# A change to a kernel

A Trainium2 kernel in raw Bass. Each change is traced through the code before it is run; then its result is given, and at the end why.

## The inputs

From the reference program:

~~~python
kernel_name = 'mk_adj_ffn_d1_adj_256_64fb1c'
~~~

The reference program's inputs, by name, type and shape:

~~~text
x: float32 [8, 2048, 256]
adj: int32 [8, 2048, 2048]
L0_gnn_W: float32 [512, 256]
L0_gnn_b: float32 [256]
L0_ffn_W_fx: float32 [512, 256]
L0_ffn_b_fx: float32 [512]
L0_ffn_W_x: float32 [512, 256]
L0_ffn_b_x: float32 [512]
L0_ffn_W_slice: float32 [64, 64]
L0_ffn_b_slice: float32 [64]
L0_ffn_temperature: float32 [1, 8, 1, 1]
L0_ffn_hy_in_w: float32 [1168, 512]
L0_ffn_hy_conv_w: float32 [640, 3]
L0_ffn_hy_conv_b: float32 [640]
L0_ffn_hy_dt_bias: float32 [8]
L0_ffn_hy_A_log: float32 [8]
L0_ffn_hy_D: float32 [8]
L0_ffn_hy_fcD_w: float32 [8, 512]
L0_ffn_hy_norm_w: float32 [512]
L0_ffn_hy_out_w: float32 [512, 512]
L0_ffn_out_w: float32 [256, 512]
L0_ffn_out_b: float32 [256]
~~~

## The kernel

This version passes the check below. Parts that the changes do not touch are left out, as marked.

~~~python
from contextlib import ExitStack
import concourse.bass as bass
from concourse import mybir
F32 = mybir.dt.float32
BF16 = mybir.dt.bfloat16
I32 = mybir.dt.int32
U32 = mybir.dt.uint32
ALU = mybir.AluOpType
ACT = mybir.ActivationFunctionType
AX_X = mybir.AxisListType.X
P = 128
B, N, C = 8, 2048, 256
# ... lines 13 to 17 left out
S = 25
TILES = N // P
PAIRS = TILES // 2
SEG = 8
NSEG = N // SEG
CAND = S + 1
TOP = 32
ROWS = N + 1
# ... lines 26 to 31 stand in the diff
            in_w_t, conv_w, conv_b, dt_bias, a_log, d_skip, fcd_t, norm_w, hyout_t, out_w_t, out_b, out):
    x_rows = x.rearrange("b n c -> (b n) c")
    out_rows = out.rearrange("b n c -> (b n) c")
    adj_rows = adj.rearrange("b n m -> (b n) m")
    tables = [nc.dram_tensor(f"normed_table{j}", (ROWS, C), F32, kind="Internal").ap() for j in range(2)]
    x2_rows = nc.dram_tensor("x2_rows", (B * N, C), F32, kind="Internal").ap()
    turned = nc.dram_tensor("turned_weights", (B * N, DI), F32, kind="Internal").ap()
    with ExitStack() as ctx:
        def sb(name, shape, dt=F32):
            return ctx.enter_context(nc.sbuf_tensor("sb_" + name, shape, dt))
        def sem(name):
            return ctx.enter_context(nc.semaphore(name))
# ... lines 44 to 47 left out
        eps_col = sb("eps_col", [P, 1])
        zeros = sb("zeros", [1, C])
# ... lines 50 to 57 left out
        wg = sb("gnn_w", [P, 4, C])
        wg_b = sb("gnn_b", [1, C])
# ... lines 60 to 77 left out
        w_out = sb("w_out", [P, 4, C])
        bout = sb("bout", [1, C])
        adj_t = sb("adj_t", [P, N], I32)
# ... lines 81 to 90 left out
        gathered = sb("gathered", [P, 2, S * C])
        agg = sb("agg", [P, C])
        agg_f = sb("agg_f", [P, C])
        x_t = sb("x_t", [P, 2, C])
        xn_t = sb("xn_t", [P, 2, C])
        h_t = sb("h_t", [P, 4, P])
        x2 = sb("x2", [P, 2, C])
        x2_back = sb("x2_back", [P, 2, C])
# ... lines 99 to 101 left out
        xn2 = sb("xn2", [P, 2, C])
# ... lines 103 to 112 left out
        out_t = sb("out_t", [P, 2, C])
        ln_x = sb("ln_x", [P, 2, C])
        ln_out = sb("ln_out", [P, 2, C])
# ... lines 116 to 140 left out
        y1 = u
        ss = sb("ss", [G, 1])
        rs = sb("rs", [G, 2])
        yg_t = u_t
        z_e, z_r, prod, bc_t, yg, ysq = (t[:, :] for t in (z_e, z_r, prod, bc_t, z_e, z_r))
# ... lines 146 to 151 stand in the diff
        swt_stored = [sem(f"swt_stored{s}") for s in range(2)]
        swcur_landed = [sem(f"swcur_landed{s}") for s in range(2)]
        x_landed = [sem(f"x_landed{s}") for s in range(2)]
        xn_landed = [sem(f"xn_landed{s}") for s in range(2)]
        lnx_landed = [sem(f"lnx_landed{s}") for s in range(2)]
        table_stored = [sem(f"table_stored{s}") for s in range(2)]
        zero_rows_stored = sem("zero_rows_stored")
        rows_gathered = [sem(f"rows_gathered{s}") for s in range(2)]
# ... lines 160 to 165 stand in the diff
        setup_psum = sem("setup_psum")
        setup_done = sem("setup_done")
        a_log_capped = sem("a_log_capped")
        neg_a_ready = sem("neg_a_ready")
        adj_used = sem("adj_used")
# ... lines 171 to 174 left out
        ln1_var_ready = sem("ln1_var_ready")
        ln1_rstd_ready = sem("ln1_rstd_ready")
        normed_ready = sem("normed_ready")
# ... lines 178 to 183 left out
        ln2_rstd_ready = sem("ln2_rstd_ready")
        x2_ready = sem("x2_ready")
        xn2_ready = sem("xn2_ready")
        xn2t_psum = sem("xn2t_psum")
        xn2t_ready = sem("xn2t_ready")
# ... lines 189 to 195 stand in the diff
        norm_used = sem("norm_used")
        exp_ready = sem("exp_ready")
        sw_ready = sem("sw_ready")
        swt_psum = sem("swt_psum")
        swt_kept = sem("swt_kept")
        swcur_free = sem("swcur_free")
        final_psum = sem("final_psum")
        out_ready = sem("out_ready")
# ... lines 204 to 208 left out
        ut_ready = sem("ut_ready")
        v_psum = sem("v_psum")
        zdt_psum = sem("zdt_psum")
        z_used = sem("z_used")
        scanned = sem("scanned")
# ... lines 214 to 220 stand in the diff
        decay_ready = sem("decay_ready")
        conv_psum = sem("conv_psum")
        conv_exp = sem("conv_exp")
        xbc_ready = sem("xbc_ready")
        spread_psum = sem("spread_psum")
# ... lines 226 to 241 left out
        def exists(m):
            return not isinstance(m, int) or 0 <= m < TOTAL
        def pairs(eng, b, start, pair, *flags):
            if start < PAIRS - 3:
                with eng.Fori(start, PAIRS - 2) as i:
# ... lines 247 to 249 left out
            pair(b, PAIRS - 2, 2, *flags)
            pair(b, PAIRS - 1, 0, *flags)
        def over_batches(eng, pair):
            pair(0, 0, 1, False, False)
            pairs(eng, 0, 1, pair, False, False)
            for i in range(MIX_PAIRS):
                pair(1, i, 1, False, True)
            pairs(eng, 1, MIX_PAIRS, pair, True, False)
            with eng.Fori(2, B - 1) as b:
                for i in range(MIX_PAIRS):
                    pair(b, i, 1, True, True)
                pairs(eng, b, MIX_PAIRS, pair, True, False)
            for i in range(PAIRS):
                pair(B - 1, i, 0, True, i < MIX_PAIRS)
        def over_batches_by_table(eng, pair):
            pair(0, 0, 1, False, 0)
            pairs(eng, 0, 1, pair, False, 0)
            with eng.Fori(0, MIX_PAIRS) as i:
                pair(1, i, 1, False, 1)
            pairs(eng, 1, MIX_PAIRS, pair, True, 1)
            with eng.Fori(0, (B - 4) // 2) as j:
                for own in range(2):
                    pairs(eng, 2 * j + 2 + own, 0, pair, True, own)
            pairs(eng, B - 2, 0, pair, True, 0)
            with eng.Fori(0, PAIRS - 3) as i:
# ... lines 275 to 303 stand in the diff
            sp.dma_start(rtemp[:, :], temperature.partition_broadcast(P)).then_inc(slices_landed, 16)
            for j in range(2):
                sp.dma_start(b_slice2[0:1, j * G:(j + 1) * G], b_slice).then_inc(slices_landed, 16)
            sp.dma_start(bx_col[:, :], b_x).then_inc(slices_landed, 16)
            chunks = "(m p) c -> p m c"
            for dst, src in (
# ... lines 310 to 323 left out
                (fcd[:, :, :], fcd_t.rearrange(chunks, p=P)),
                (normw[:, :], norm_w),
                (w_hyout[:, 0:2, :], hyout_t[0:2 * P].rearrange(chunks, p=P)),
                (w_hyout[:, 2:4, :], hyout_t[2 * P:].rearrange(chunks, p=P)),
                (w_out[:, :, :], out_w_t.rearrange(chunks, p=P)),
# ... lines 329 to 337 stand in the diff
                sp.dma_start(sw_cur[:, s, :], turned[bass.ds(m * P, P), :]).then_inc(swcur_landed[s], 16)
                sp.wait_ge(out_ready, m + 1)
                sp.wait_ge(x2_stored[s], 16 * loads + 16)
                sp.dma_start(x2_back[:, s, :], x2_rows[bass.ds(m * P, P), :]).then_inc(x2_landed[s], 16)
            def store_finished(m, s):
                sp.wait_ge(out_ready, m + 3)
                sp.dma_start(out_rows[bass.ds(m * P, P), :], out_t[:, s, :]).then_inc(out_stored[s], 16)
            def pair(b, i, prepare, finish, own):
                p = b * PAIRS + i
                for s in range(2):
                    n = 2 * p + s
                    sp.wait_ge(xn_free, n + 1)
                    sp.wait_ge(table_stored[s], 16 * (p + 2))
                    sp.dma_start(xn_t[:, s, :], tables[own][bass.ds((2 * i + s) * P, P), :]).then_inc(xn_landed[s], 16)
                    if exists(n + 1):
                        sp.wait_ge(x_free, n + 1)
                        sp.dma_start(x_t[:, 1 - s, :], x_rows[bass.ds((n + 1) * P, P), :]
                                     ).then_inc(x_landed[1 - s], 16)
                    for slot, q in to_normalise(p, s, prepare):
# ... lines 357 to 364 stand in the diff
                        sp.dma_start(tables[1 - own][bass.ds(row, P), :], ln_out[:, slot, :]
# ... lines 366 to 380 stand in the diff
            with sp.Fori(first // 2, TOTAL // 2 - 1) as q:
                for s in range(2):
                    load_to_finish(2 * q + 2 + s, s, q + 2)
                    store_finished(2 * q + s, s)
            for s in range(2):
                store_finished(TOTAL - 2 + s, s)
            for s in range(2):
                sp.wait_ge(out_stored[s], 16 * (TOTAL // 2 + 1))
                sp.wait_ge(table_stored[s], 16 * (TOTAL // 2 + 1))
                sp.wait_ge(swt_stored[s], 16 * (TOTAL // 2 + 1))
                sp.wait_ge(x2_stored[s], 16 * (TOTAL // 2 + 1))
            sp.wait_ge(zero_rows_stored, 32)
        @block.gpsimd
        def _(pool):
            steps = [0]
            def stepped(ins):
                steps[0] += 1
                ins.then_inc(const_step, 1)
            def wait_steps():
                pool.wait_ge(const_step, steps[0])
# ... lines 401 to 406 left out
            stepped(pool.memset(eps_col[:, :], LN_EPS))
# ... lines 408 to 430 left out
            diagonal(head_sel[32:64, :, G:P], 0, [[-1, H], [0, G]])
            diagonal(head_of_row[32:64, :], 0, [[-1, H]])
            wait_steps()
            for h in range(H):
                stepped(pool.tensor_tensor(delta[:, h, :], ident[:, 0:G], ident[:, G:P], ALU.add))
# ... lines 436 to 441 stand in the diff
                    n = 2 * p + s
                    pool.wait_ge(table_stored[0], 16 * (PAIRS * (b + 1) + 1))
                    pool.wait_ge(table_stored[1], 16 * (PAIRS * (b + 1) + 1))
                    pool.wait_ge(gather_free, n + 1)
                    pool.wait_ge(indices_ready, n + 1)
                    pool.sem_inc(gathers_begun, 1)
                    for k in range(S):
                        pool.indirect_dma_start(
                            out=gathered[:, s, k * C:(k + 1) * C], out_offset=None, in_=tables[own],
                            in_offset=bass.IndirectOffsetOnAxis(ap=indices[:, s, k:k + 1], axis=0),
# ... lines 452 to 454 left out
        def _(v):
            def ln1_stats(s, loads):
                v.wait_ge(lnx_landed[s], 16 * loads)
                v.bn_stats(stats1[:, s, :], ln_x[:, s, :])
                v.drain()
                v.bn_aggr(mv1[:, s, :], stats1[:, s, :]).then_inc(ln1_var_ready, 1)
            def make_keys(m):
                v.wait_ge(bits_psum, m + 1)
                v.scalar_tensor_tensor(out=keys[:, :], in0=bank[7][:, C:2 * C], scalar=0.0, in1=seg_base[:, :],
                                       op0=ALU.is_gt, op1=ALU.mult)
                v.drain()
                v.tensor_tensor(keys[:, :], keys[:, :], bank[7][:, C:2 * C], ALU.add).then_inc(keys_ready, 1)
            def top32(*jobs):
                for r in range(TOP // 8):
                    v.drain()
                    for best, values in jobs:
                        v.max(best[:, 8 * r:8 * r + 8], values)
                    if r < TOP // 8 - 1:
                        v.drain()
# ... lines 474 to 477 left out
            def unpack_segments():
                v.drain()
                v.tensor_copy(top_int[:, :], top_keys[:, :])
                v.drain()
# ... lines 482 to 484 left out
                v.drain()
                v.tensor_tensor(cand[:, :, :], top_base[:, 0:CAND].unsqueeze(2).to_broadcast([P, CAND, SEG]),
                                bit_index[:, :].unsqueeze(1).to_broadcast([P, CAND, SEG]), ALU.subtract)
                v.drain()
                v.scalar_tensor_tensor(out=cand[:, :, :].rearrange("p s e -> p (s e)"),
                                       in0=cand_bit[:, :, :].rearrange("p s e -> p (s e)"), scalar=0.0,
                                       in1=cand[:, :, :].rearrange("p s e -> p (s e)"),
                                       op0=ALU.is_gt, op1=ALU.mult)
            def table_indices(s):
                v.tensor_scalar(indices[:, s, 0:S], first[:, 0:S], -1.0, float(N), ALU.mult, ALU.add
                                ).then_inc(indices_ready, 1)
            def maximum_floor(s):
                v.tensor_scalar(floor[:, s:s + 1], first[:, S:S + 1], 0.0, -BIG, ALU.is_gt, ALU.mult)
# ... lines 498 to 503 left out
            v.drain()
            v.sem_inc(dve_consts, 1)
            v.sem_inc(gather_free, 2)
            v.sem_inc(x_free, 1)
            v.sem_inc(swt_kept, 2)
            v.sem_inc(out_ready, 2)
# ... lines 510 to 518 stand in the diff
                top32(by_segment)
                unpack_segments()
                if m < 3:
                    top32(by_column)
                if m < 2:
# ... lines 524 to 533 stand in the diff
            v.reciprocal(rtemp[:, :], rtemp[:, :])
            v.drain()
            for k in range(2):
                v.wait_ge(setup_psum, k + 1)
                v.tensor_tensor(wlog[:, k, :].rearrange("p (h g) -> p h g", h=H),
                                bank[3 + k][:, :].rearrange("p (h g) -> p h g", h=H),
                                rtemp[:, :].unsqueeze(2).to_broadcast([P, H, G]), ALU.mult)
            v.wait_ge(setup_psum, 3)
            v.tensor_tensor(blog[:, :].rearrange("p (h g) -> p h g", h=H),
                            bank[5][0:1, :].rearrange("p (h g) -> p h g", h=H),
                            rtemp[0:1, :].unsqueeze(2).to_broadcast([1, H, G]), ALU.mult)
            v.wait_ge(weights_landed, 16 * N_WEIGHTS)
            v.tensor_scalar(neg_a[:, :], neg_a[:, :], 88.0, None, ALU.min).then_inc(a_log_capped, 1)
            for k in range(4):
                v.tensor_scalar(w_hyout[:, k, :], w_hyout[:, k, :], normw[:, k:k + 1], None, ALU.mult)
            v.wait_ge(neg_a_ready, 1)
            v.tensor_scalar(neg_a[:, :], neg_a[:, :], -1.0, None, ALU.mult)
            v.drain()
            v.sem_inc(setup_done, 1)
            def finish_tile(m, s, q):
                v.wait_ge(x2_landed[s], 16 * (q + 1))
                v.wait_ge(out_stored[s], 16 * (q + 1))
                v.wait_ge(final_psum, m + 1)
                v.tensor_tensor(out_t[:, s, :], x2_back[:, s, :], bank[7][:, 0:C], ALU.add).then_inc(out_ready, 1)
            def head_maxima(m):
                v.wait_ge(logits_psum, m + 1)
                v.tensor_reduce(head_max[:, :], bank[5][:, :].rearrange("p (h g) -> p h g", h=H), AX_X, ALU.max)
                v.drain()
                v.tensor_scalar(head_neg[:, :], head_max[:, :], -1.0, None, ALU.mult).then_inc(max_ready, 1)
            def slice_weights(m):
                v.wait_ge(exp_ready, m + 1)
                v.reciprocal(head_rec[:, :], head_sum[:, :])
                v.drain()
                v.tensor_tensor(sw[:, :].rearrange("p (h g) -> p h g", h=H),
                                expo[:, :].rearrange("p (h g) -> p h g", h=H),
                                head_rec[:, :].unsqueeze(2).to_broadcast([P, H, G]), ALU.mult
# ... lines 570 to 573 left out
            def pair(b, i, prepare, finish, mixing):
                p = b * PAIRS + i
                for s in range(2):
                    n = 2 * p + s
                    v.wait_ge(rows_gathered[s], 16 * S * (p + 1))
                    if exists(n + 2):
                        table_indices(s)
                    v.tensor_reduce(agg[:, :], gathered[:, s, :].rearrange("p (k c) -> p c k", k=S), AX_X, ALU.max
                                    ).then_inc(gather_free, 1)
                    v.drain()
                    v.tensor_scalar(agg_f[:, :], agg[:, :], floor[:, s:s + 1], None, ALU.max).then_inc(agg_ready, 1)
                    if mixing:
                        mix_steps(b, i, s, 0)
                    if exists(n - 1):
                        head_maxima(n - 1)
                    for slot, q in to_normalise(p, s, prepare):
                        ln1_stats(slot, q + 1)
                    if exists(n + 4):
                        make_keys(n + 4)
                    if exists(n + 2):
                        maximum_floor(s)
                    if exists(n + 4):
                        top32(by_segment, by_column)
                    elif exists(n + 3):
                        top32(by_column)
                    if mixing:
                        mix_steps(b, i, s, 1)
                    if exists(n - 1):
                        slice_weights(n - 1)
                    v.wait_ge(x_landed[s], 16 * (p + 1))
                    v.wait_ge(x2_stored[s], 16 * (p + 1))
                    v.wait_ge(gnn_psum, n + 1)
                    v.scalar_tensor_tensor(out=x2[:, s, :], in0=bank[4][:, 0:C], scalar=0.0, in1=x_t[:, s, :],
                                           op0=ALU.max, op1=ALU.add).then_inc(x2_ready, 1)
                    v.drain()
                    v.bn_stats(stats2[:, :], x2[:, s, :]).then_inc(x_free, 1)
                    v.drain()
# ... lines 611 to 622 stand in the diff
                v.drain()
                v.memset(norm_sum[:, :], 0.0)
                v.wait_ge(sums_psum, done)
                v.tensor_copy(tok_sum[:, 1, :], bank[1][:, :]).then_inc(sums_copied, 1)
            def slice_tokens(done):
# ... lines 628 to 630 left out
                v.tensor_tensor(u[:, :].rearrange(by_head, h=H), bfx[:, :].rearrange(by_head, h=H),
                                bank[6][0:G, 0:H].unsqueeze(2).to_broadcast([G, H, HP]), ALU.mult)
                v.drain()
                v.reciprocal(rden[:, :], den[:, :])
                v.tensor_tensor(u[:, :], u[:, :], bank[2][0:G, :], ALU.add)
                v.drain()
                v.tensor_tensor(u[:, :].rearrange(by_head, h=H), u[:, :].rearrange(by_head, h=H),
                                rden[:, :].unsqueeze(2).to_broadcast([G, H, HP]), ALU.mult).then_inc(u_ready, 1)
            def conv_taps(done):
                v.wait_ge(v_psum, done)
                taps = conv_bc[:, :].rearrange("p (c k) -> p k c", k=K3)
                for k in range(K3):
                    v.tensor_tensor(v3[:, k, 0:DI], bank[2][0:G, :], taps[:, k, 0:DI], ALU.mult)
                    last = v.tensor_tensor(v3[:, k, DI:CONV], bank[6][0:G, 0:2 * NS], taps[:, k, DI:CONV], ALU.mult)
                last.then_inc(v3_ready, 1)
            def decays(done):
# ... lines 647 to 650 left out
                v.drain()
                v.tensor_copy(dt_blocks[0:32, 0:G], dt_v[0:32, :])
                v.tensor_copy(dt_blocks[32:64, G:P], dt_v[32:64, :])
                v.tensor_scalar(log_decay[:, :], dt_v[:, :], neg_a[:, 0:1], None, ALU.mult)
                v.reciprocal(z_r, z_r)
                v.drain()
                v.memset(log_decay[:, 0:1], -1e30).then_inc(log_decay_ready, 1)
                v.tensor_tensor(z_r, z_r, bank[2][0:G, :], ALU.mult).then_inc(z_used, 1)
            def conv_silu(done):
                v.wait_ge(conv_exp, done)
                v.tensor_scalar(xbc[:, :], xbc[:, :], 1.0, None, ALU.add)
                v.drain()
                v.reciprocal(xbc[:, :], xbc[:, :])
                v.drain()
                v.tensor_tensor(xbc[:, 0:DI], xbc[:, 0:DI], bank[2][:, :], ALU.mult)
                v.tensor_tensor(xbc[:, DI:CONV], xbc[:, DI:CONV], bank[6][:, 0:2 * NS], ALU.mult
                                ).then_inc(xbc_ready, 1)
            def scan_decays(done):
                v.wait_ge(spread_psum, done)
                v.tensor_tensor_scan(prod, bank[2][:, :], delta[:, :, :].rearrange("p h t -> p (h t)"),
                                     0.0, ALU.mult, ALU.add).then_inc(scanned, 1)
            def mixing_weights(done):
# ... lines 673 to 677 left out
                v.drain()
                v.tensor_tensor(prod3, prod3, gram[:, :].unsqueeze(1).to_broadcast([P, H, G]), ALU.mult)
                v.drain()
                v.tensor_tensor(w_mix[0:G, :, 1:G], prod3[0:G, :, 0:G - 1],
                                dt_col[0:G].unsqueeze(2).to_broadcast([G, H, G - 1]), ALU.mult)
                v.tensor_tensor(w_mix[G:P, :, 0:G - 1], prod3[G:P, :, G - 2::-1],
                                dt_col[G:P].unsqueeze(2).to_broadcast([G, H, G - 1]), ALU.mult
                                ).then_inc(wmix_ready, 1)
            def gate(done):
                v.wait_ge(y_psum, done)
                v.tensor_tensor(y1[:, :].rearrange("p (h c) -> p h c", h=H),
                                xbc[0:G, 0:DI].rearrange("p (h c) -> p h c", h=H),
                                bank[6][0:G, 400:400 + H].unsqueeze(2).to_broadcast([G, H, HP]), ALU.mult)
                v.drain()
                v.tensor_tensor(y1[:, :], y1[:, :], bank[2][0:G, :], ALU.add)
                v.drain()
                v.tensor_tensor(yg, y1[:, :], z_r, ALU.mult)
                v.drain()
                v.tensor_tensor_reduce(out=ysq, in0=yg, in1=yg, scale=1.0, scalar=0.0,
                                       op0=ALU.mult, op1=ALU.add, accum_out=ss[:, :]).then_inc(ss_ready, 1)
            def divide_by_root(done):
                v.wait_ge(rs_ready, done)
                v.tensor_scalar(yg, yg, rs[:, 1:2], None, ALU.mult).then_inc(yg_ready, 1)
# ... lines 701 to 705 left out
            def keep_mix(done):
                v.wait_ge(mix_psum, done)
                v.tensor_copy(mix[:, 2, :], bank[6][:, 0:C])
                v.wait_ge(mix3_psum, done)
                v.tensor_copy(mix[:, 3, :], bank[2][:, 0:C]).then_inc(mix_ready, 1)
            steps = {(1, 0): (copy_sums,), (1, 2): (slice_tokens,), (2, 2): (conv_taps,), (4, 0): (decays,),
                     (5, 0): (conv_silu,), (5, 2): (scan_decays,), (6, 1): (mixing_weights,), (7, 0): (gate,),
                     (7, 1): (divide_by_root,), (8, 1): (pair_outputs,), (9, 2): (keep_mix,)}
            def mix_steps(b, i, s, point):
                for step in steps.get((2 * i + s, point), ()):
                    step(b)
            over_batches(v, pair)
# ... lines 718 to 729 stand in the diff
        @block.scalar
        def _(act):
            def normalise(dst, src, mv, part, ready):
                nc.scalar.activation(part[:, 0:1], mv[:, 1:2], ACT.Ln, bias=eps_col[:, 0:1])
                nc.scalar.activation(part[:, 2:3], mv[:, 0:1], ACT.Copy, scale=-1.0)
                act.drain()
                nc.scalar.activation(part[:, 1:2], part[:, 0:1], ACT.Exp, scale=-0.5)
                act.drain()
                nc.scalar.activation(part[:, 3:4], part[:, 2:3], ACT.Identity, scale=part[:, 1:2])
                act.drain()
                nc.scalar.activation(dst, src, ACT.Identity, scale=part[:, 1:2], bias=part[:, 3:4]
                                     ).then_inc(ready, 1)
            def normalise1(m, s, q):
                act.wait_ge(table_stored[s], 16 * (q + 1))
                act.wait_ge(ln1_var_ready, m + 1)
                normalise(ln_out[:, s, :], ln_x[:, s, :], mv1[:, s, :], rstd1, normed_ready)
            def make_mask(m):
                act.wait_ge(adj_landed, 16 * (m + 1))
                if not isinstance(m, int) or m > 0:
                    act.wait_ge(bits_psum, m)
                nc.scalar.activation(mask[:, :], adj_t[:, :], ACT.Sign).then_inc(adj_used, 1)
                act.drain()
                nc.scalar.activation(mask[:, :], mask[:, :], ACT.Square).then_inc(masked, 1)
            def exponentials(m):
                act.wait_ge(max_ready, m + 1)
                for h in range(H):
                    cols = slice(h * G, (h + 1) * G)
                    last = nc.scalar.activation(expo[:, cols], bank[5][:, cols], ACT.Exp, bias=head_neg[:, h:h + 1],
                                                accum_out=head_sum[:, h:h + 1])
                last.then_inc(exp_ready, 1)
            def keep_turned(m, s, q):
                act.wait_ge(swt_stored[s], 16 * (q + 1))
                act.wait_ge(swt_psum, m + 1)
                nc.scalar.activation(swt_out[:, s, :], bank[3][:, :], ACT.Copy).then_inc(swt_kept, 1)
                act.wait_ge(swt_kept, m + 3)
# ... lines 765 to 775 stand in the diff
            def pair(b, i, prepare, finish, mixing):
                p = b * PAIRS + i
                for s in range(2):
                    n = 2 * p + s
                    if mixing:
                        mix_steps(b, i, s, 0)
                    if exists(n - 1):
                        exponentials(n - 1)
                    for slot, q in to_normalise(p, s, prepare):
                        normalise1(2 * q + slot, slot, q)
# ... lines 786 to 788 left out
                    if exists(n + 5):
                        make_mask(n + 5)
                    if mixing:
                        mix_steps(b, i, s, 1)
                    if exists(n - 1):
# ... lines 794 to 797 left out
                    nc.scalar.activation(xn2_t[:, :, :], bank[4][:, C:2 * C].rearrange("p (m c) -> p m c", m=2),
                                         ACT.Copy).then_inc(xn2t_ready, 1)
                    if mixing and (2 * i + s, 2) in steps:
                        act.wait_ge(norm_used, n + 1)
                        mix_steps(b, i, s, 2)
# ... lines 803 to 809 left out
            def softplus(done):
                act.wait_ge(zdt_psum, done)
                nc.scalar.activation(dt_y[0:32, :], bank[6][0:32, P:P + G], ACT.Identity, bias=dt_b[0:32, 0:1])
                nc.scalar.activation(dt_y[32:64, :], bank[6][32:64, P:P + G][:, ::-1], ACT.Identity,
                                     bias=dt_b[32:64, 0:1])
                act.drain()
                nc.scalar.activation(dt_a[:, :], dt_y[:, :], ACT.Abs)
                nc.scalar.activation(z_e, bank[2][0:G, :], ACT.Exp, scale=-1.0)
                act.drain()
                nc.scalar.activation(dt_a[:, :], dt_a[:, :], ACT.Exp, scale=-1.0)
                act.drain()
                nc.scalar.activation(dt_l[:, :], dt_a[:, :], ACT.Ln, bias=ones_col[0:G, 0:1]
                                     ).then_inc(softplus_parts, 1)
            def exp_decays(done):
                act.wait_ge(log_decay_ready, done)
                nc.scalar.activation(decay[:, :], log_decay[:, :], ACT.Exp).then_inc(decay_ready, 1)
            def conv_exps(done):
                act.wait_ge(conv_psum, done)
                nc.scalar.activation(xbc[:, 0:DI], bank[2][:, :], ACT.Exp, scale=-1.0)
                nc.scalar.activation(xbc[:, DI:CONV], bank[6][:, 0:2 * NS], ACT.Exp, scale=-1.0
# ... lines 830 to 837 left out
            def root_mean_square(done):
                act.wait_ge(ss_ready, done)
                nc.scalar.activation(rs[:, 0:1], ss[:, :], ACT.Ln, scale=1.0 / DI, bias=eps_col[0:G, 0:1])
                act.drain()
                nc.scalar.activation(rs[:, 1:2], rs[:, 0:1], ACT.Exp, scale=-0.5).then_inc(rs_ready, 1)
# ... lines 843 to 850 left out
            steps = {(1, 0): (copy_sums,), (2, 0): (copy_u,), (3, 2): (softplus,), (4, 2): (exp_decays, conv_exps),
                     (5, 2): (copy_bc,), (6, 1): (copy_xs,), (7, 0): (root_mean_square,), (7, 2): (copy_yg,),
                     (9, 2): (keep_mix,)}
            def mix_steps(b, i, s, point):
                for step in steps.get((2 * i + s, point), ()):
                    step(b)
            over_batches(act, pair)
            exponentials(TOTAL - 1)
            keep_turned(TOTAL - 1, 1, TOTAL // 2 - 1)
            act.wait_ge(norm_used, TOTAL + 1)
            for at in sorted(steps):
                if keep_mix in steps[at]:
                    act.wait_ge(swcur_free, TOTAL - TILES + 2)
                for step in steps[at]:
                    step(B)
        @block.tensor
        def _(pe):
# ... lines 868 to 874 left out
            def finish_tile(m, s, loads, mixes):
                pe.wait_ge(mix_ready, mixes)
                pe.wait_ge(swcur_landed[s], 16 * loads)
                for k in range(4):
                    last = mm(bank[7][:, 0:C], sw_cur[:, s, k * P:(k + 1) * P], mix[:, k, :],
                              start=(k == 0), stop=False)
                last.then_inc(swcur_free, 1)
                mm(bank[7][:, 0:C], ones[:, :], bout[:, :], start=False, stop=True).then_inc(final_psum, 1)
            def pack_bits(m):
                pe.wait_ge(masked, m + 1)
                if not isinstance(m, int) or m > 0:
                    pe.wait_ge(keys_ready, m)
                columns = mask[:, :].rearrange("p (g e) -> p e g", e=SEG)
                for e in range(SEG):
                    last = mm(bank[7][:, C:2 * C], pack[:, e, :], columns[:, e, :], start=(e == 0), stop=(e == SEG - 1))
                last.then_inc(bits_psum, 1)
            def add_slices(m, s):
# ... lines 892 to 897 left out
                    last = mm(bank[6][:, 508 + k:509 + k], sw[:, k * P:(k + 1) * P], ones_col[:, :],
                              start=True, stop=True)
                last.then_inc(norm_psum, 1)
                for k in range(2):
                    mm(bank[k][:, :], xn2[:, s, k * P:(k + 1) * P], sw[:, :], start=False, stop=False,
# ... lines 903 to 908 stand in the diff
                    last = mm(bank[3 + k][:, m * P:(m + 1) * P], w_x_raw[:, m, k * P:(k + 1) * P], slice_pair[:, :],
                              start=True, stop=True)
                last.then_inc(setup_psum, 1)
            for m in range(4):
# ... lines 913 to 919 stand in the diff
            pe.sem_inc(swcur_free, 2)
            pe.sem_inc(xn_free, 2)
            pe.wait_ge(setup_done, 1)
            pe.wait_ge(weights_landed, 16 * N_WEIGHTS)
            def pair(b, i, prepare, finish, mixing):
                p = b * PAIRS + i
                for s in range(2):
# ... lines 927 to 933 left out
                    if mixing and (2 * i + s, 0) in steps:
                        pe.wait_ge(norm_used, n)
                        mix_steps(b, i, s, 0)
                    pe.wait_ge(agg_ready, n + 1)
                    for k in range(2):
                        last = nc.tensor.transpose(bank[3][:, (2 + k) * P:(3 + k) * P], agg_f[:, k * P:(k + 1) * P],
                                                   ident[:, :])
                    last.then_inc(h_psum, 1)
                    pe.wait_ge(h_ready, n + 1)
# ... lines 943 to 956 stand in the diff
                        add_slices(n - 1, 1 - s)
                    pe.wait_ge(xn2_ready, n + 1)
                    for k in range(2):
                        last = nc.tensor.transpose(bank[4][:, C + k * P:C + (k + 1) * P],
                                                   xn2[:, s, k * P:(k + 1) * P], ident[:, :])
                    last.then_inc(xn2t_psum, 1)
                    pe.wait_ge(xn2t_ready, n + 1)
                    for k in range(2):
                        mm(bank[5][:, :], xn2_t[:, k, :], wlog[:, k, :], start=(k == 0), stop=False)
                    mm(bank[5][:, :], ones[:, :], blog[:, :], start=False, stop=True).then_inc(logits_psum, 1)
# ... lines 967 to 972 stand in the diff
                              stop=True, skip_group_check=True)
                last.then_inc(sums_psum, 1)
            def slice_tokens(done):
                pe.wait_ge(sums_copied, 2 * done)
                open_sums()
                for h in range(H):
                    cols = slice(h * HP, (h + 1) * HP)
# ... lines 980 to 1048 left out
            def make_mix(done):
                pe.wait_ge(ot_ready, done)
                for m in range(3):
                    dst = bank[2][:, m * C:(m + 1) * C] if m < 2 else bank[6][:, 0:C]
                    last = mm(dst, ot_pair[:, m, :], w_out[:, m, :], start=True, stop=True)
                last.then_inc(mix_psum, 1)
            def end_mix(done):
                pe.wait_ge(mix_half, done)
                mm(bank[2][:, 0:C], ot_pair[:, 3, :], w_out[:, 3, :], start=True, stop=True).then_inc(mix3_psum, 1)
            steps = {(0, 2): (close_sums,), (1, 1): (slice_tokens,), (2, 0): (turn_tokens,), (2, 1): (project_xbc,),
                     (3, 0): (project_gate,), (4, 1): (convolve,), (5, 1): (spread,), (6, 0): (correlate,),
                     (6, 2): (outputs,), (7, 1): (turn_outputs,), (8, 0): (project_out,), (9, 0): (make_mix,),
                     (9, 2): (end_mix,)}
            def mix_steps(b, i, s, point):
                for step in steps.get((2 * i + s, point), ()):
                    step(b)
# ... lines 1065 to 1077 stand in the diff
                    finish_tile(2 * q + s, s, q + 1, B)
def kernel(x, adj, L0_gnn_W, L0_gnn_b, L0_ffn_W_fx, L0_ffn_b_fx, L0_ffn_W_x, L0_ffn_b_x, L0_ffn_W_slice,
           L0_ffn_b_slice, L0_ffn_temperature, L0_ffn_hy_in_w, L0_ffn_hy_conv_w, L0_ffn_hy_conv_b,
           L0_ffn_hy_dt_bias, L0_ffn_hy_A_log, L0_ffn_hy_D, L0_ffn_hy_fcD_w, L0_ffn_hy_norm_w,
           L0_ffn_hy_out_w, L0_ffn_out_w, L0_ffn_out_b):
# ... lines 1083 to 1103 left out
    args["out"] = nc.dram_tensor("out_x", (B, N, C), F32, kind="ExternalOutput").ap()
# ... lines 1105 to 1107 left out
~~~

## The check

Each version is built for the chip and then run in the instruction-level simulator with its race detector on. The run must end, and the outputs must be finite and agree with the reference within bounds. A version can fail by a data race, a semaphore race, a deadlock, NaN or inf, wrong values, a read of memory that it has not written, or a refusal by the build. The simulator fills memory that was never written with NaN and refuses most reads of bytes that still belong to an earlier tile.

## Change 1, to the kernel above

~~~diff
--- before.py
+++ after.py
@@ -26,6 +26,8 @@
 LN_EPS = 1e-5
 BIG = 3.0e38
 TOTAL = B * TILES
+CHUNK = 4
+CATCH_UP = TOTAL - TILES // 3 - 1
 MIX_PAIRS = 5
 LAG = TILES + 2 * MIX_PAIRS
 def adj_ffn(nc, x, adj, gnn_w, gnn_b, wfx_t, b_fx, w_x, b_x, wslice_t, b_slice, temperature,
@@ -146,6 +148,12 @@
         ot_pair = sb("ot_pair", [P, 4, P])
         mix = sb("mix", [P, 4, C])
         w_x_raw = mix[:, :, :]
+        first_x = gathered[:, 0, 0:TILES * C].rearrange("p (m c) -> p m c", m=TILES)
+        first_stats = gathered[:, 1, 0:TILES * 6].rearrange("p (m c) -> p m c", m=TILES)
+        first_mv = gathered[:, 1, TILES * 6:TILES * 8].rearrange("p (m c) -> p m c", m=TILES)
+        first_rstd = gathered[:, 1, TILES * 8:TILES * 9]
+        first_x_landed = [sem(f"first_x_landed{k}") for k in range(TILES // CHUNK)]
+        first_table_stored = sem("first_table_stored")
         adj_landed = sem("adj_landed")
         x2_stored = [sem(f"x2_stored{s}") for s in range(2)]
         x2_landed = [sem(f"x2_landed{s}") for s in range(2)]
@@ -160,6 +168,9 @@
         out_stored = [sem(f"out_stored{s}") for s in range(2)]
         weights_landed = sem("weights_landed")
         slices_landed = sem("slices_landed")
+        first_var_ready = sem("first_var_ready")
+        first_rstd_ready = sem("first_rstd_ready")
+        first_normed = sem("first_normed")
         consts_ready = sem("consts_ready")
         const_step = sem("const_step")
         dve_consts = sem("dve_consts")
@@ -189,7 +200,6 @@
         logits_psum = sem("logits_psum")
         max_ready = sem("max_ready")
         masked = sem("masked")
-        mask_step = sem("mask_step")
         bits_psum = sem("bits_psum")
         keys_ready = sem("keys_ready")
         norm_psum = sem("norm_psum")
@@ -214,7 +224,6 @@
         xs_copied = sem("xs_copied")
         mix3_psum = sem("mix3_psum")
         mix_half = sem("mix_half")
-        sums_opened = sem("sums_opened")
         v3_ready = sem("v3_ready")
         softplus_parts = sem("softplus_parts")
         log_decay_ready = sem("log_decay_ready")
@@ -275,29 +284,36 @@
                 pair(B - 1, i, 0, True, 1)
             for i in range(PAIRS - 3, PAIRS):
                 pair(B - 1, i, 0, True, 1)
+        def to_finish(n, p, s):
+            if isinstance(n, int) and n >= CATCH_UP:
+                start = CATCH_UP - LAG + 3 * (n - CATCH_UP)
+                return [(m, m % 2, m // 2) for m in range(start, min(start + 3, TOTAL - TILES))]
+            return [(n - LAG, s, p - LAG // 2)]
         def to_normalise(p, s, prepare):
             if prepare == 2:
                 return [(slot, p + PAIRS + s) for slot in range(2)]
             return [(s, p + PAIRS)] if prepare else []
         @block.sync
         def _(sp):
-            for s in range(2):
-                sp.dma_start(ln_x[:, s, :], x_rows[s * P:(s + 1) * P, :]).then_inc(lnx_landed[s], 16)
+            for k in range(TILES // CHUNK):
+                rows = slice(k * CHUNK * P, (k + 1) * CHUNK * P)
+                sp.dma_start(first_x[:, k * CHUNK:(k + 1) * CHUNK, :], x_rows[rows, :].rearrange("(m p) c -> p m c", p=P)
+                             ).then_inc(first_x_landed[k], 16)
             sp.dma_start(adj_t[:, :], adj_rows[0:P, :]).then_inc(adj_landed, 16)
-            with sp.Fori(0, PAIRS - 1) as i:
-                for s in range(2):
-                    m = 2 * i + s
-                    sp.wait_ge(normed_ready, m + 1)
-                    sp.dma_start(tables[0][bass.ds(m * P, P), :], ln_out[:, s, :]).then_inc(table_stored[s], 16)
-                    sp.dma_start(ln_x[:, s, :], x_rows[bass.ds((m + 2) * P, P), :]).then_inc(lnx_landed[s], 16)
-            for s in range(2):
-                m = TILES - 2 + s
-                sp.wait_ge(normed_ready, m + 1)
-                sp.dma_start(tables[0][m * P:(m + 1) * P, :], ln_out[:, s, :]).then_inc(table_stored[s], 16)
-            sp.dma_start(x_t[:, 0, :], x_rows[0:P, :]).then_inc(x_landed[0], 16)
             sp.wait_ge(dve_consts, 1)
             for j in range(2):
                 sp.dma_start(tables[j][N:ROWS, :], zeros[:, :]).then_inc(zero_rows_stored, 16)
+            sp.dma_start(x_t[:, 0, :], x_rows[0:P, :]).then_inc(x_landed[0], 16)
+            def load_adjacency(m):
+                sp.wait_ge(adj_used, m)
+                sp.dma_start(adj_t[:, :], adj_rows[m * P:(m + 1) * P, :]).then_inc(adj_landed, 16)
+            load_adjacency(1)
+            for k in range(TILES // CHUNK):
+                rows = slice(k * CHUNK * P, (k + 1) * CHUNK * P)
+                sp.wait_ge(first_normed, k + 1)
+                sp.dma_start(tables[0][rows, :].rearrange("(m p) c -> p m c", p=P), first_x[:, k * CHUNK:(k + 1) * CHUNK, :]
+                             ).then_inc(first_table_stored, 16)
+            load_adjacency(2)
             sp.dma_start(slice_pair[0:G, 0:G], wslice_t).then_inc(slices_landed, 16)
             sp.dma_start(slice_pair[G:P, G:P], wslice_t).then_inc(slices_landed, 16)
             sp.dma_start(w_x_raw, w_x.rearrange("(m p) c -> p m c", p=P)).then_inc(slices_landed, 16)
@@ -329,9 +345,9 @@
                 (bout[:, :], out_b),
             ):
                 sp.dma_start(dst, src).then_inc(weights_landed, 16)
-            for m in range(1, 6):
-                sp.wait_ge(adj_used, m)
-                sp.dma_start(adj_t[:, :], adj_rows[m * P:(m + 1) * P, :]).then_inc(adj_landed, 16)
+            for m in range(3, 6):
+                load_adjacency(m)
+            sp.wait_ge(first_table_stored, 16 * TILES // CHUNK)
             def load_to_finish(m, s, loads):
                 sp.wait_ge(swcur_free, m + 1)
                 sp.wait_ge(swt_stored[s], 16 * loads + 16)
@@ -357,8 +373,9 @@
                         sp.wait_ge(normed_ready, 2 * q + slot - 1)
                         sp.dma_start(ln_x[:, slot, :], x_rows[bass.ds((2 * q + slot) * P, P), :]
                                      ).then_inc(lnx_landed[slot], 16)
-                    if finish:
-                        load_to_finish(n - LAG, s, p - LAG // 2 + 1)
+                    ending = to_finish(n, p, s) if finish else []
+                    for m, slot, q in ending[:2]:
+                        load_to_finish(m, slot, q + 1)
                     for slot, q in to_normalise(p, s, prepare):
                         row = (2 * i + s if prepare == 1 else 2 * (i + s) + slot) * P
                         sp.wait_ge(normed_ready, 2 * q + slot + 1)
@@ -366,15 +383,16 @@
                                      ).then_inc(table_stored[slot], 16)
                     sp.wait_ge(x2_ready, n + 1)
                     sp.dma_start(x2_rows[bass.ds(n * P, P), :], x2[:, s, :]).then_inc(x2_stored[s], 16)
-                    if finish:
-                        store_finished(n - LAG, s)
+                    for m, slot, q in ending[:1]:
+                        store_finished(m, slot)
                     if exists(n + 6):
                         sp.wait_ge(adj_used, n + 6)
                         sp.dma_start(adj_t[:, :], adj_rows[bass.ds((n + 6) * P, P), :]).then_inc(adj_landed, 16)
+                    for m, slot, q in ending[2:]:
+                        load_to_finish(m, slot, q + 1)
+                    for m, slot, q in ending[1:]:
+                        store_finished(m, slot)
             over_batches_by_table(sp, pair)
-            for m in range(TOTAL - LAG, TOTAL - TILES):
-                load_to_finish(m, m % 2, m // 2 + 1)
-                store_finished(m, m % 2)
             first = TOTAL - TILES
             for s in range(2):
                 load_to_finish(first + s, s, first // 2 + 1)
@@ -436,6 +454,7 @@
             wait_steps()
             pool.sem_inc(consts_ready, 1)
             pool.wait_ge(zero_rows_stored, 32)
+            pool.wait_ge(first_table_stored, 16 * TILES // CHUNK)
             def pair(b, i, prepare, finish, own):
                 p = b * PAIRS + i
                 for s in range(2):
@@ -510,9 +529,27 @@
             v.sem_inc(norm_used, 1)
             for s in range(2):
                 v.sem_inc(table_stored[s], 16)
+                v.sem_inc(table_stored[s], 16 * PAIRS)
+                v.sem_inc(lnx_landed[s], 16 * PAIRS)
                 v.sem_inc(swt_stored[s], 16)
                 v.sem_inc(x2_stored[s], 16)
                 v.sem_inc(out_stored[s], 16)
+            v.sem_inc(ln1_var_ready, TILES)
+            v.sem_inc(normed_ready, TILES)
+            for m in range(TILES):
+                if m % CHUNK == 0:
+                    v.wait_ge(first_x_landed[m // CHUNK], 16)
+                v.bn_stats(first_stats[:, m, :], first_x[:, m, :])
+            v.drain()
+            for m in range(TILES):
+                last = v.bn_aggr(first_mv[:, m, :], first_stats[:, m, :])
+            last.then_inc(first_var_ready, 1)
+            v.wait_ge(first_rstd_ready, 1)
+            for m in range(TILES):
+                last = v.tensor_scalar(first_x[:, m, :], first_x[:, m, :], first_mv[:, m, 0:1], first_rstd[:, m:m + 1],
+                                       ALU.subtract, ALU.mult)
+                if m % CHUNK == CHUNK - 1:
+                    last.then_inc(first_normed, 1)
             v.wait_ge(consts_ready, 1)
             for m in range(4):
                 make_keys(m)
@@ -524,10 +561,6 @@
                     v.drain()
                     table_indices(m)
                     maximum_floor(m)
-                if m == 0:
-                    with v.Fori(0, PAIRS) as i:
-                        for s in range(2):
-                            ln1_stats(s, i + 1)
             v.wait_ge(slices_landed, 16 * N_SLICE_LOADS)
             v.tensor_scalar(rtemp[:, :], rtemp[:, :], 1e-6, None, ALU.max)
             v.drain()
@@ -611,12 +644,15 @@
                     v.bn_aggr(mv2[:, :], stats2[:, :]).then_inc(ln2_var_ready, 1)
                     if exists(n + 4):
                         unpack_segments()
-                    if finish and exists(n - LAG):
-                        finish_tile(n - LAG, s, p - LAG // 2)
+                    ending = to_finish(n, p, s) if finish else []
+                    for m, slot, q in ending[:1]:
+                        finish_tile(m, slot, q)
                     if exists(n - 1):
                         add_norm(n - 1)
                     if mixing:
                         mix_steps(b, i, s, 2)
+                    for m, slot, q in ending[1:]:
+                        finish_tile(m, slot, q)
             def copy_sums(done):
                 v.drain()
                 v.tensor_copy(snorm[:, :], norm_sum[:, :])
@@ -718,12 +754,9 @@
             head_maxima(TOTAL - 1)
             slice_weights(TOTAL - 1)
             add_norm(TOTAL - 1)
-            for i in range(MIX_PAIRS):
-                for s in range(2):
-                    mix_steps(B, i, s, 0)
-                    mix_steps(B, i, s, 1)
-                    finish_tile(TOTAL - LAG + 2 * i + s, s, (TOTAL - LAG) // 2 + i)
-                    mix_steps(B, i, s, 2)
+            for at in sorted(steps):
+                for step in steps[at]:
+                    step(B)
             with v.Fori((TOTAL - TILES) // 2, TOTAL // 2) as q:
                 for s in range(2):
                     finish_tile(2 * q + s, s, q)
@@ -765,11 +798,11 @@
                 act.dma_start(turned[bass.ds(m * P, P), :], swt_out[:, s, :]).then_inc(swt_stored[s], 16)
             act.preload_act_table_set("natural_log_exp_and_others")
             act.wait_ge(consts_ready, 1)
-            make_mask(0)
-            with act.Fori(0, PAIRS) as i:
-                for s in range(2):
-                    normalise1(2 * i + s, s, i)
-            for m in range(1, 5):
+            act.wait_ge(first_var_ready, 1)
+            nc.scalar.activation(first_rstd, first_mv[:, :, 1], ACT.Ln, bias=eps_col[:, 0:1])
+            act.drain()
+            nc.scalar.activation(first_rstd, first_rstd, ACT.Exp, scale=-0.5).then_inc(first_rstd_ready, 1)
+            for m in range(5):
                 make_mask(m)
             act.wait_ge(a_log_capped, 1)
             nc.scalar.activation(neg_a[:, :], neg_a[:, :], ACT.Exp).then_inc(neg_a_ready, 1)
@@ -903,6 +936,7 @@
                        skip_group_check=True)
             pe.wait_ge(consts_ready, 1)
             pack_bits(0)
+            pack_bits(1)
             pe.wait_ge(slices_landed, 16 * N_SLICE_LOADS)
             for k in range(2):
                 for m in range(4):
@@ -913,7 +947,7 @@
                 mm(bank[5][0:1, m * P:(m + 1) * P], bx_col[:, m:m + 1], slice_pair[:, :], start=True, stop=False)
                 last = mm(bank[5][0:1, m * P:(m + 1) * P], ones[0:1, 0:1], b_slice2[:, :], start=False, stop=True)
             last.then_inc(setup_psum, 1)
-            for m in range(1, 5):
+            for m in range(2, 5):
                 pack_bits(m)
             pe.wait_ge(dve_consts, 1)
             open_sums()
@@ -943,14 +977,15 @@
                     for k in range(4):
                         mm(bank[4][:, 0:C], h_t[:, k, :], wg[:, k, :], start=(k == 0), stop=False)
                     mm(bank[4][:, 0:C], ones[:, :], wg_b[:, :], start=False, stop=True).then_inc(gnn_psum, 1)
+                    ending = to_finish(n, p, s) if finish else []
                     if finish:
-                        pe.wait_ge(out_ready, n - LAG + 2)
+                        pe.wait_ge(out_ready, ending[0][0] + 2)
                     if exists(n + 5):
                         pack_bits(n + 5)
                     else:
                         pe.wait_ge(keys_ready, TOTAL)
-                    if finish:
-                        finish_tile(n - LAG, s, p - LAG // 2 + 1, b - 1 if mixing else b)
+                    for m, slot, q in ending[:1]:
+                        finish_tile(m, slot, q + 1, b - 1 if mixing else b)
                     if mixing:
                         mix_steps(b, i, s, 1)
                     if exists(n - 1):
@@ -967,6 +1002,9 @@
                     if mixing and (2 * i + s, 2) in steps:
                         pe.wait_ge(norm_used, n + 1)
                         mix_steps(b, i, s, 2)
+                    for m, slot, q in ending[1:]:
+                        pe.wait_ge(out_ready, m + 2)
+                        finish_tile(m, slot, q + 1, b)
             def close_sums(done):
                 for k in range(2):
                     last = mm(bank[k][:, :], zeros[0:1, 0:P], zeros[0:1, 0:1].to_broadcast([1, DI]), start=False,
@@ -1065,13 +1103,9 @@
             over_batches(pe, pair)
             add_slices(TOTAL - 1, 1)
             pe.wait_ge(norm_used, TOTAL + 1)
-            for i in range(MIX_PAIRS):
-                for s in range(2):
-                    mix_steps(B, i, s, 0)
-                    mix_steps(B, i, s, 1)
-                    pe.wait_ge(out_ready, TOTAL - LAG + 2 * i + s + 2)
-                    finish_tile(TOTAL - LAG + 2 * i + s, s, (TOTAL - LAG) // 2 + i + 1, B - 1)
-                    mix_steps(B, i, s, 2)
+            for at in sorted(steps):
+                for step in steps[at]:
+                    step(B)
             with pe.Fori((TOTAL - TILES) // 2, TOTAL // 2) as q:
                 for s in range(2):
                     pe.wait_ge(out_ready, 2 * q + s + 2)
~~~

### Trace

1. Hunks in order.
- Constants: `CHUNK = 4`, `CATCH_UP = 128 - 5 - 1 = 122`. `LAG` is 26.
- Views `first_x`, `first_stats`, `first_mv` and `first_rstd` over `gathered`, with new landed and stored semaphores.
- Three more semaphores; `mask_step` and `sums_opened` go.
- `to_finish` lists the tiles to finish.
- SP prologue: four chunk loads, zero rows earlier, `load_adjacency`, four chunk stores.
- SP adjacency 3 to 5, then a wait on `first_table_stored`; SP pair uses `ending`, and its catch-up tail goes.
- Pool: one more wait.
- DVE: preset counts and batch 0 normalisation; `ln1_stats` prologue removed; pair and tail changed.
- ACT: one Ln/Exp for all tiles, then masks 0 to 4.
- PE: `pack_bits(1)` moved before setup; `ending`; plain tail.

2. Do the views fit? `gathered` is [128, 2, 6400]. `first_x` takes 16*256 = 4096 of slot 0. Slot 1 holds 96 + 32 + 16 = 144 elements. The ranges are disjoint and add no SBUF. Each chunk DMA keeps partitions in dim 0 on the SBUF side, as the Trainium skill demands, with `(m p) c` blocked on the DRAM side.

3. Who writes before each first read? DVE waits on `first_x_landed[m // CHUNK]` at 16, one semaphore per DMA. `bn_stats` writes `first_stats`, `v.drain()` follows, and `bn_aggr` writes `first_mv`. The last `bn_aggr` increments `first_var_ready`, and the DVE queue is strict FIFO. ACT waits for `first_var_ready` and `consts_ready` (`eps_col`), does Ln, drains, does Exp, and increments `first_rstd_ready`. DVE waits on that, so both pointer scalars, `first_mv[:, m, 0:1]` and `first_rstd[:, m:m + 1]`, are settled and both fp32. The value is (x - mean) * exp(-0.5 ln(var + eps)), the formula of `normalise`.

4. Can a gather overwrite `first_x` while a store still reads it? SP stores chunk k after `first_normed >= k + 1`, which the last tile of the chunk increments. Four stores share one semaphore, but it is waited on only at 16*16//4 = 64, the full sum. Pool waits there before any gather. The DVE and ACT uses of slot 1 all precede the fourth `first_normed`, so they precede 64 too. SP's reads of `tables[0]` also come after its own wait at 64. Both readers are ordered.

5. Preset counts. `table_stored[s]` becomes 16 + 128 = 144, equal to the old initial value plus 8 stores. Pool at b=0 waits for 144, and SP at p=8 waits for 160, which needs a real store. `lnx_landed[s]` is 128; the first `ln1_stats` has q=8 and waits for 144, so one real load. `ln1_var_ready` and `normed_ready` are 16. The first `ln_x` load waits for `normed_ready >= 15`, while ACT's first own increment makes 17, after `ln1_var_ready >= 17`. Could SP's DMA increment overtake DVE's preset of `lnx_landed`? DVE issues that before `normed_ready`, on which the load waits. ACT's `normalise1(16, 0, 8)` waits for `table_stored` 144, satisfied with `ln_out` still unused.

6. Prologue cycle? SP needs `dve_consts`, then `adj_used >= 1`. ACT reaches `make_mask(0)` after `first_var_ready`, whose loads SP issued first. SP then needs `first_normed`, which needs only ACT's Exp. `load_adjacency(2)` needs Sign of mask 1, hence `adj_landed` 32 and `bits_psum` 1: PE's `pack_bits(0)` waits only for consts and mask 0. `pack_bits(1)` needs `keys_ready` 1, from DVE's `make_keys(0)`, which waits on no slice load. Then PE waits for `slices_landed`, which SP issues after adjacency 2. `pack_bits(2)` follows setup; ACT's `make_mask(2)` needs `bits_psum` 2 and adjacency 2, both available. Adjacency 3 needs `adj_used` 3. Adjacency 5 needs `adj_used` 5, from `make_mask(4)` after `bits_psum` 4. DVE's m=3 uses `bits_psum` 4 too. No cycle.

7. Does `to_finish` cover each tile once? n=121 gives 95; 122 gives 96, 97, 98; 123 gives 99 to 101; 124 gives 102 to 104; 125 gives 105 to 107; 126 gives 108 to 110; 127 gives 111 alone, cut by 112. The compute engines run the last batch with Python `i`. SP's loop covers i 0 to 4, n at most 121, and i from 5 is Python, n from 122. All engines switch at the same tile.

8. Pair 122 by hand. SP loads 96 (`swcur_free >= 97`, tile 94 done) and 97 (`out_ready >= 98`, tile 95 done). PE waits for `out_ready >= 98`, packs bits 127, whose adjacency was loaded at n=121, and finishes 96. DVE finishes 96, giving `out_ready` 99. SP stores 96 and loads 98 at `swcur_free >= 99` and `out_ready >= 99`. PE at the pair's end waits for 99 and finishes 97; DVE after `add_norm(121)` finishes 97, giving 100. PE waits for 100 and finishes 98; DVE's `out_stored[0] >= 16*50` is met by the store of 96. SP stores 97 and 98 on counts 100 and 101. Nothing here needs SP's pair 123. At 127 `ending` has one item; every slice copes.

9. Bank 7 conflict? DVE reads its C:2C half in `make_keys(127)` in pair 123, after finishing 98 in pair 122, so PE's writes for 97 and 98 are over. PE in pair 123 waits for `out_ready >= 101` and `keys_ready >= 128` before finishing 99. The further ones each wait for `out_ready >= m + 2`, so the previous read is over.

10. Which mix do 96 to 111 use? Pairs from i=5 have `mixing` false, so PE asks `mix_ready` for b = 7, the mix of batch 6. Tiles 86 to 95 keep `b - 1`. The mix of batch 7 must not replace it early: ACT waits for `swcur_free >= 114`, that is 2 + 112, reached by tile 111 in pair 127. DVE's `keep_mix` waits for `mix_psum` 8, behind all those PE reads in program order. The final loop starts at 112, with `loads` 57 on both SP and PE.

11. Removed tail waits. The old PE tail had `out_ready` waits between steps, which also tied PE to DVE. Is a WAR in banks 2 or 6 now open? `sorted(steps)` keeps the same step order, and ACT's tail was already such a loop, with its one wait for `swcur_free` before `keep_mix`. Printed handshakes include `sums_copied`, `ot_ready`, `mix_half` and `mix3_psum`, with DVE raising, among others, `z_used`, `scanned`, `v3_ready` and `xbc_ready`. PE's waits on the latter lie in lines 980 to 1048, left out. `norm_used >= TOTAL + 1` stays before the loop. Nothing printed opens a race; this remains a residue.

12. Semaphores: 8 added, 2 removed. The total cannot be formed from the printed lines, though the visible ones are well below 256. Uses of the removed names are not visible in any printed line.

13. Weighing. No fault is found. The riskiest new access is the gather into `gathered` over bytes the table stores read; Pool's wait for `first_table_stored` at 64 closes it. What is left is the unseen PE waits of the tail. The forecast is a pass.

Verdict before the run: it passes the check (chance of passing: 84 in 100).

### Result

The version passed the check.

## Why change 1 passed

A near version failed with a semaphore race:

~~~text
SemaphoreRace: DVE (I-5788) waits for semaphore $100 first_x_landed >= 16, which can be met by SP (I-52) (incremented it to 16) and also by SP (I-55) (incremented it to 64): on hardware the wait may pass after either.
~~~

From that version to this one:

~~~diff
--- before.py
+++ after.py
@@ -153,5 +153,5 @@
         first_mv = gathered[:, 1, TILES * 6:TILES * 8].rearrange("p (m c) -> p m c", m=TILES)
         first_rstd = gathered[:, 1, TILES * 8:TILES * 9]
-        first_x_landed = sem("first_x_landed")
+        first_x_landed = [sem(f"first_x_landed{k}") for k in range(TILES // CHUNK)]
         first_table_stored = sem("first_table_stored")
         adj_landed = sem("adj_landed")
@@ -201,5 +201,4 @@
         max_ready = sem("max_ready")
         masked = sem("masked")
-        mask_step = sem("mask_step")
         bits_psum = sem("bits_psum")
         keys_ready = sem("keys_ready")
@@ -226,5 +225,4 @@
         mix3_psum = sem("mix3_psum")
         mix_half = sem("mix_half")
-        sums_opened = sem("sums_opened")
         v3_ready = sem("v3_ready")
         softplus_parts = sem("softplus_parts")
@@ -301,5 +299,5 @@
                 rows = slice(k * CHUNK * P, (k + 1) * CHUNK * P)
                 sp.dma_start(first_x[:, k * CHUNK:(k + 1) * CHUNK, :], x_rows[rows, :].rearrange("(m p) c -> p m c", p=P)
-                             ).then_inc(first_x_landed, 16)
+                             ).then_inc(first_x_landed[k], 16)
             sp.dma_start(adj_t[:, :], adj_rows[0:P, :]).then_inc(adj_landed, 16)
             sp.wait_ge(dve_consts, 1)
@@ -541,5 +539,5 @@
             for m in range(TILES):
                 if m % CHUNK == 0:
-                    v.wait_ge(first_x_landed, 16 * (m // CHUNK + 1))
+                    v.wait_ge(first_x_landed[m // CHUNK], 16)
                 v.bn_stats(first_stats[:, m, :], first_x[:, m, :])
             v.drain()
~~~

The place most easily broken is the first read of `first_x`. SP issues four chunk loads with no wait between them, and DVE consumes chunk k while later ones may be in flight.

In the near version all four add 16 to one semaphore, and DVE waits for `16 * (m // CHUNK + 1)`. The message shows the first such wait, `>= 16`, can be met by I-52 (count 16) or I-55 (count 64). I-52 is likely the first load and I-55 the fourth. The SP queue does not order their completion. The Trainium skill's DMA page states the rule: a count shared by DMAs in flight may fill before the earlier data has landed, and one semaphore is needed per in-flight slot. The message reports a case of it: the fourth load's increment is ordered neither after the wait nor after the first load's increment.

Here `.then_inc(first_x_landed[k], 16)` and `v.wait_ge(first_x_landed[m // CHUNK], 16)` give each chunk its own full count.

`first_table_stored` is still shared by four stores, but both waits ask for `16 * TILES // CHUNK` = 64, the whole sum, so no subset can meet them. The wait on Pool also keeps the gathers off `first_x` until the stores have read it. The catch-up tiles are held by `pe.wait_ge(out_ready, m + 2)` and, for the mix, by `act.wait_ge(swcur_free, TOTAL - TILES + 2)`.

On a chip. No chip run of this version is shown, and a pass in the simulator leaves that open.

The trace in hindsight. The forecast was right. Step 3 decided it with "one semaphore per DMA", and step 4 made the matching check that the shared store semaphore is waited on only at 64. Step 11 left open the PE waits of the tail, which lie in left-out lines; in the simulator the pass settles that doubt. It also settles step 12: the semaphores fit, and no unseen line needs `mask_step` or `sums_opened`. Step 13 ranked the gather over `gathered` as riskiest, whereas the near run broke at the chunk loads that step 3 had closed.

To carry over. When one load is split into several DMAs issued back to back and the consumer takes them piece by piece, check that each piece has its own semaphore; a shared one is sound only where every increment that a wait does not count is ordered after that wait or after the increments it counts, or where every wait asks for the full sum.
